# A change to a kernel

A Trainium2 kernel in raw Bass. Each change is traced through the code before it is run; then its result is given, and at the end why.

## The inputs

From the reference program:

~~~python
kernel_name = 'mk_gnn_preln_d2_gnn_r32_e39a25'
~~~

The reference program's inputs, by name, type and shape:

~~~text
x: float32 [3125, 128]
src: int32 [103125]
dst: int32 [103125]
edge_attr_64: float32 [103125, 64]
L0_gnn_W1: float32 [128, 256]
L0_gnn_a_src1: float32 [256]
L0_gnn_a_dst1: float32 [256]
L0_gnn_b1: float32 [256]
L0_gnn_W2: float32 [256, 128]
L0_gnn_a_src2: float32 [128]
L0_gnn_a_dst2: float32 [128]
L0_gnn_b2: float32 [128]
L1_gnn_W: float32 [128, 128]
L1_gnn_att_src: float32 [128]
L1_gnn_att_dst: float32 [128]
L1_gnn_bias: float32 [128]
L1_gnn_We: float32 [64, 128]
L1_gnn_be: float32 [128]
~~~

## The kernel

This version passes the check below. Parts that the changes do not touch are left out, as marked.

~~~python
from collections import namedtuple
from contextlib import ExitStack
import concourse.bass as bass
from concourse import mybir
def gat_stack_kernel(nc, x, edges, apart, W1, a_src1, a_dst1, b1, W2, a_src2, a_dst2, b2,
                     W3, a_src3, a_dst3, b3, out):
    fp32, bf16 = mybir.dt.float32, mybir.dt.bfloat16
    i32, u8, fp8 = mybir.dt.int32, mybir.dt.uint8, mybir.dt.float8e3
    ALU, ACT, AX = mybir.AluOpType, mybir.ActivationFunctionType, mybir.AxisListType
    MAX_OVER_PARTITIONS = bass.bass_isa.ReduceOp.max
    N, D = x.shape
    E = edges.shape[0]
# ... lines 13 to 15 left out
    T = N // P
# ... lines 17 to 30 left out
    NC = T // CT
    CD = CT * P
    CW = CD // WQ
    RING = 8
# ... lines 35 to 43 left out
    LARGEST = 3.4028234663852886e38
# ... lines 45 to 60 left out
    with ctx:
# ... lines 62 to 72 left out
        scratch = sb("scratch", [128, SCRATCH])
# ... lines 74 to 133 left out
        r_src = [sb(f"r_src{i}", [P, T]) for i in range(2)]
# ... lines 135 to 143 left out
        ga = [gathered[:, :, :].rearrange("p g e -> p (g e)").bitcast(fp32)[:, i * CD:(i + 1) * CD] for i in range(2)]
# ... lines 145 to 169 left out
        slot = [ring[s % RING if s < T - 1 else RING] for s in range(T)]
# ... lines 171 to 293 left out
        over_done = sem("over_done")
        rowmax_ok = sem("rowmax_ok")
        first_max = sem("first_max")
# ... lines 297 to 307 left out
        careful_extg = sem("careful_extg")
        careful_scal = sem("careful_scal")
        kappa_one = sem("kappa_one")
        arrived = sem("arrived")
        x_again = sem("x_again")
        y_ready = sem("y_ready")
        careful_y = sem("careful_y")
        out_done = sem("out_done")
        rest_in = sem("rest_in")
        rest_e = sem("rest_e")
        rest_mx = sem("rest_mx")
        rest_p = sem("rest_p")
        rest_pe = sem("rest_pe")
        Steps = namedtuple("Steps", "top_done top_T top_max m_lin rows_ready pe_done raw_ready raw_used z_lin rz_ready "
                                    "x_ready ln_lin ln_stats ln_pool ln_ready g_ready feat_T feat_sb h1_ps h1_half "
                                    "h1_rest h1_sb new_ps new_sb res_lin")
        F = Steps(*(sem(name) for name in Steps._fields))
        K = Steps(*(sem("careful_" + name) for name in Steps._fields))
        N_WEIGHTS, N_CONSTS, KEY_STEPS = 15, 8, 9
        LAYERS = 3
        Q = LAYERS * NC
        AHEAD = 2
        PASS_AHEAD = 6
        EARLY_TILES = 15
        LATE = 20
        FEATS = tuple((t, min(t + 4, T)) for t in range(0, T, 4))
        OWN = ((), (15, 18, 20, 22), (1, 4, 7, 10, 13, 15, 18, 20, 22), (1, 5, 9, 13, 16, 19, 22), (0, 2, 4, 7, 10, 12, 14, 16, 18, 20, 22))
        KEYS_TILE = 4
        FEAT_AT = tuple(KEYS_TILE + 2 + r for r in range(len(FEATS)))
        EXT_AT = FEAT_AT[-1] + 3
        OVER_AT = EXT_AT + 2
        EXPS_AT = OVER_AT + 1
        SECOND = 0
        EARLY_AT, EARLY_TO = EXPS_AT + 4, NT - 4
        EARLY = {t: [] for t in range(NT)}
        for n_ in range(T + SECOND):
            EARLY[EARLY_AT + n_ * (EARLY_TO - EARLY_AT) // (T + SECOND)].append((n_ // T, n_ % T))
        MOVE_AT = max(t for t in range(NT) if any(q == 0 for q, s in EARLY[t])) + 1
        def slot_left(p):
            last = T + p - RING - (1 if p < RING else 0)
            return 1 + max(t for t in EARLY if divmod(last, T) in EARLY[t])
        AHEAD_OF_LAYERS = {t: [p for p in range(SECOND, SECOND + PASS_AHEAD) if p not in OWN[1] and t == slot_left(p)]
                           for t in range(NT + 1)}
        B2_AT = (4, 8, 10, 14, 16)
        ODD = tuple(range(3, T, 2))
        MORE = (0, 6, 12, 18, 22)
        TURN_MORE = (20, 22)
        At = namedtuple("At", "tops chain kappa z stats pool pe act rest_pe rest_act")
        CAREFUL = (At(1, (3, 4, 5, 6), 6, (8, 9, 10), None, (14,), (12, 15, 21), (14, 17, 23), 18, 20),
                   At(1, (3, 4, 5, 6), 6, (8, 9, 10), (13, 14), (14, 19), (18, None, 21), (16, 20, 23), None, None),
                   At(1, (3, 4, 5, 6), 6, (8, 9, 10), None, (14, 17, 20), (None,) * 3, (None,) * 3, None, None))
        FIRST_LAYER = (None,
                       At(14, (15, 15, 16, 16), 16, (17, 17, 18), None, (23,), (21, 23, 27), (23, 25, 29), 25, 27),
                       At(10, (11, 11, 12, 12), 12, (13, 13, 14), None, (20,), (17, 20, 25), (19, 22, 27), 22, 24),
                       At(4, (5, 5, 6, 6), 6, (7, 7, 8), None, (16,), (13, 16, 22), (15, 18, 24), 19, 21))
        USUAL = (At(1, (3, 4, 5, 6), 6, (8, 9, 10), None, (14,), (12, 15, 21), (14, 17, 23), 18, 20),
                 At(1, (2, 2, 3, 3), 4, (4, 4, 4), (9, 9), (11, 15), (15, None, 17), (14, 16, 19), None, None),
                 At(1, (3, 4, 5, 6), 6, (8, 9, 10), None, (14, 17, 20), (None,) * 3, (None,) * 3, None, None))
        BEFORE_LAST = (At(1, (3, 4, 5, 6), 6, (8, 9, 10), None, (14,), (12, 14, 19), (13, 16, 21), 17, 18),
                       At(1, (2, 2, 3, 3), 4, (4, 4, 4), (9, 9), (11, 15), (15, None, 17), (14, 16, 19), None, None))
        TURN = (At(None, (1, 1, 2, 2), 3, (3, 3, 3), None, (11,), (7, 9, 13), (9, 12, 15), 11, 13),
                At(None, (1, 1, 2, 2), 3, (3, 3, 3), (8, 8), (11, 15), (13, None, 15), (13, 14, 16), None, None))
        EXPS = {(0, 0): 1, (1, 0): 2, (1, EARLY_TILES): 3, (1, LATE): 4, (2, 0): 5, (2, EARLY_TILES): 6, (2, LATE): 7}
        EXT_NO = (1, 2, 4)
        LINES = {(0, 0): 1, (1, 0): 2, (1, EARLY_TILES): 3, (2, 0): 4, (2, EARLY_TILES): 5}
        HALVES = ((0, 3), (3, CT))
        def turn(q):
            return q and q % NC == 0
        def spread_tops(q, k0, k1, s0, s1):
            return tuple((s0 + (k - k0) * (s1 - s0) // (k1 - k0), q, k) for k in range(k0, k1))
        AFTER = T
        FIRST_TOPS = (None,
                      spread_tops(0, AHEAD, T, 0, 13) + spread_tops(1, 0, 10, 14, 25) + spread_tops(1, 10, 14, AFTER, AFTER),
                      spread_tops(1, 14, T, 0, 10) + spread_tops(2, 0, 17, 10, 25) + spread_tops(2, 17, 21, AFTER, AFTER),
                      spread_tops(2, 21, T, 0, 4) + spread_tops(3, 0, T, 4, 24) + spread_tops(4, 0, AHEAD, AFTER, AFTER))
        def pool_tiles(q):
            if q < len(OWN):
                return tuple(s for s in range(T) if s not in OWN[q])
            if q < NC:
                return ODD
# ... lines 388 to 394 stand in the diff
            L = (q - 1) // NC
            if q < len(FIRST_LAYER):
                return FIRST_LAYER[q]
            return TURN[L] if turn(q) else BEFORE_LAST[L] if q % NC == NC - 1 and L < 2 else USUAL[L]
        def in_odd(k, q=None):
            if q in (1, 2):
                return k % 2 == 1 and not any(at_ == AFTER and (c, k) == (q, k_) for at_, c, k_ in FIRST_TOPS[q])
            return k >= AHEAD and k % 2 == 1
        LAST_ODD = max(k for k in range(T) if in_odd(k))
        def tops_before_rows(q):
            if q in (2, 3):
                c, k = min((c, k) for at_, c, k in FIRST_TOPS[q - 1] if at_ == AFTER)
                return c * (T + 1) + k
            return q * (T + 1) if q > 1 else 0
        def top_at(q, k):
            if turn(q) and k >= LATE:
                return (21, 21, 22, 22, 23)[k - LATE]
            return (k - AHEAD) * (T - 4) // (T - 1 - AHEAD)
        def join_at(q):
            return top_at(q, T - 1) if turn(q) else top_at(q, T - 1) + 1
        def rows_at(q):
            return 23 if turn(q) else 22
# ... lines 417 to 423 stand in the diff
            return pool_no(q, s) - act_no(q, s)
        def prod_no(q, s):
            return q * T + s - pool_no(q, s)
        def pass_at(q, s):
            if turn(q) and s >= LATE:
                return q * T + 20 + (s - LATE) // 2
            if q and turn(q - 1) and s < PASS_AHEAD:
                return q * T + max(s - PASS_AHEAD, LATE + 2 - T)
            return q * T + s - PASS_AHEAD
        def slot_free(n):
            s = n % T
            return n - RING if s < RING else n - (RING - 1) if s < T - 1 else n - (T - 1)
        block = ctx.enter_context(nc.Block())
        @block.sync
        def _(sp):
            sp.dma_start(sample_i[:, :], apart[0, :, :]).then_inc(edges_in, 16)
            sp.dma_start(w1[:, :], W1).then_inc(weights_in, 16)
            sp.dma_start(w2[:, :, 0:D], W2.rearrange("(k p) f -> p k f", p=128)).then_inc(weights_in, 16)
            sp.dma_start(w3[:, 0:D], W3).then_inc(weights_in, 16)
            for k in range(KH):
                sp.dma_start(b1c[:, k:k + 1], b1[128 * k:128 * (k + 1)].unsqueeze(1)).then_inc(weights_in, 16)
            for i, a in enumerate((a_src1, a_dst1)):
                for k in range(KH):
                    sp.dma_start(av1[:, k, i:i + 1], a[128 * k:128 * (k + 1)].unsqueeze(1)).then_inc(weights_in, 16)
            for v, pair in ((av2, (a_src2, a_dst2)), (av3, (a_src3, a_dst3))):
                for i, a in enumerate(pair):
                    sp.dma_start(v[:, i:i + 1], a.unsqueeze(1)).then_inc(weights_in, 16)
            sp.dma_start(b2r[:, :], b2.unsqueeze(0).broadcast_to([P, D])).then_inc(weights_in, 16)
            sp.dma_start(b3r[:, :], b3.unsqueeze(0).broadcast_to([P, D])).then_inc(weights_in, 16)
            sp.wait_ge(first_in, 16)
            sp.dma_start(xr[:, :, :], x_v).then_inc(x_in, 16)
            sp.wait_ge(gather_in, 16 * (WG - 1))
            sp.wait_ge(x_in, 16)
            sp.dma_start(edge_sb[:, :, :], edges.rearrange("(p k) c -> p k c", p=P)).then_inc(edges_in, 16)
            sp.wait_ge(edges_in, 32)
            def store(c):
                sp.wait_ge(y_ready, c + 1)
                sp.dma_start(out_v[:, c * CT:(c + 1) * CT, :], xr[:, c * CT:(c + 1) * CT, :]).then_inc(out_done, 16)
            def write_lines(L, t0, t1):
                sp.wait_ge(g_done, LINES[L, t0])
                sp.dma_start(g_d[L, t0 * P:t1 * P].rearrange("(t p) -> p t", p=P), g_row[L % 2][:, t0:t1],
                             allow_slow_non_contiguous=True).then_inc(lines_stored, 16)
            def ga_load(q):
                L, c = q // NC, q % NC
                sp.wait_ge(lines_stored, 16 * LINES[L, 0 if L == 0 or c < EARLY_TILES // CT else EARLY_TILES])
                if q > 1:
                    sp.wait_ge(over_done, act_no(q - 1, 0))
                    sp.wait_ge(first_max, max_no(q - 1, 0))
                if q:
                    sp.wait_ge(ga_loaded, 16 * q)
                sp.dma_start(ga[q % 2], g_d[L, c * CD:(c + 1) * CD].unsqueeze(0).broadcast_to([P, CD])
                             ).then_inc(ga_loaded, 16)
            def write_extremes(e):
                sp.wait_ge(ext_ready, e + 1)
                sp.dma_start(ext_d[e, :].rearrange("(p i) -> p i", i=2), ext[:, :]).then_inc(ext_out, 16)
            def spread_extremes(e):
                sp.wait_ge(ext_out, 16 * (e + 1))
                sp.dma_start(ext_rows, ext_d[e, :].unsqueeze(0).broadcast_to([P, 2 * P])).then_inc(ext_in, 16)
            def chunk(q):
                L, c = q // NC, q % NC
                for s in range(T):
                    if s == 0 and q and q < Q - 1 and c < NC - 1:
                        ga_load(q + 1)
                    if c == NC - 1 and L < LAYERS - 1:
                        if s == 1:
                            write_extremes(2 * L + 1)
                        if s == 3:
                            spread_extremes(2 * L + 1)
                        if s == 9:
                            write_lines(L + 1, 0, EARLY_TILES)
                        if s == 16:
                            ga_load(q + 1)
                    if turn(q):
                        if s == LATE:
                            write_extremes(2 * L)
                        if s == T - 1:
                            spread_extremes(2 * L)
                    if L and c == 1 and s == 1:
                        write_lines(L, EARLY_TILES, T)
                    if L == LAYERS - 1 and c and s == 22:
# ... lines 504 to 509 left out
            for q in range(Q):
# ... lines 511 to 544 left out
        def _(pool):
# ... lines 546 to 571 left out
                g.tensor_scalar(r, var, EPS, None, ALU.add).then_inc(S.ln_pool, 1)
                pool.wait_ge(S.ln_pool, n + 1)
                g.tensor_tensor(r, r, half, ALU.pow).then_inc(S.ln_pool, 1)
                g.tensor_scalar(nb, mean, -1.0, None, ALU.mult).then_inc(S.ln_pool, 1)
                pool.wait_ge(S.ln_pool, n + 3)
                g.tensor_tensor(nb, nb, r, ALU.mult).then_inc(S.ln_ready, 1)
            def late_keys():
                hi, lo, dl, ok, tmp, src, dst = (plane[:, 1:WG, :] for plane in (k_hi, k_lo, k_dl, k_ok, k_tmp, src_i, dst_i))
                pool.wait_ge(gather_in, 16 * (WG - 1))
                g.tensor_copy(dl, dst).then_inc(key_lin, 1)
                g.tensor_copy(lo, src).then_inc(key_lin, 1)
                pool.wait_ge(key_lin, 1)
                g.tensor_tensor(dl, dl, win_base[:, 1:WG].unsqueeze(2).broadcast_to([P, WG - 1, SLOTS]),
                                ALU.subtract).then_inc(key_lin, 1)
                pool.wait_ge(key_lin, 2)
                g.tensor_scalar(hi, lo, 1.0 / P, -0.5 + 0.5 / P, ALU.mult, ALU.add).then_inc(key_lin, 1)
                pool.wait_ge(key_lin, 3)
                g.tensor_scalar(ok, dl, float(WQ - 1), 0.0, ALU.min, ALU.max).then_inc(clamp_ok, 1)
                pool.wait_ge(key_lin, 4)
                g.tensor_scalar(hi, hi, MAGIC, 1.0, ALU.add, ALU.mult).then_inc(key_lin, 1)
                pool.wait_ge(key_lin, 5)
                g.tensor_scalar(hi, hi, -MAGIC, 1.0, ALU.add, ALU.mult).then_inc(key_lin, 1)
                pool.wait_ge(key_lin, 6)
                g.tensor_scalar(tmp, hi, -float(P), 0.0, ALU.mult, ALU.add).then_inc(key_lin, 1)
                g.tensor_scalar(hi, hi, float(WQ), 1.0, ALU.mult, ALU.add).then_inc(key_lin, 1)
                pool.wait_ge(key_lin, 7)
                g.tensor_tensor(lo, lo, tmp, ALU.add).then_inc(late_ok, 1)
                pool.wait_ge(key_lin, 8)
                g.tensor_tensor(hi, hi, dl, ALU.add).then_inc(key_lin, 1)
                pool.wait_ge(key_lin, 9)
                pool.wait_ge(inside_ok, 1)
                g.tensor_tensor(hi, hi, ok, ALU.mult).then_inc(late_ok, 1)
            late_keys()
            pool.wait_ge(F.ln_stats, 1)
            norm_scalars(F, mv[:, :, 1], mv[:, :, 0], rstd[:, :], nbias[:, :], neghalf[:, :], 0)
            def normalise_first(r):
                t0, t1 = FEATS[r]
                h, by = hA[:, t0:t1, 0:D], [P, t1 - t0, D]
                g.tensor_tensor(h, xr[:, t0:t1, :], rstd[:, t0:t1].unsqueeze(2).broadcast_to(by), ALU.mult).then_inc(key_lin, 1)
                pool.wait_ge(key_lin, KEY_STEPS + 2 * r + 1)
                g.tensor_tensor(h, h, nbias[:, t0:t1].unsqueeze(2).broadcast_to(by), ALU.add).then_inc(key_lin, 1)
                pool.wait_ge(key_lin, KEY_STEPS + 2 * r + 2)
                g.tensor_scalar(h, h, LARGEST, 0.0, ALU.min, ALU.max).then_inc(g0_ready, 1)
            pool.wait_ge(before_sum, 1)
            pool.wait_ge(F.ln_ready, 1)
            for r in range(len(FEATS)):
                normalise_first(r)
            def scalars(L):
                most, least = extg[L % 2][:, 0:1], extg[L % 2][:, 1:2]
                high, low = wide_ext[L % 2][:, 0:1], wide_ext[L % 2][:, 1:2]
                width, margin = spread[L % 2][:, 0:1], spread[L % 2][:, 1:2]
                n = 5 * L
                pool.wait_ge(extg_ready, L + 1)
                g.tensor_tensor(width, most, least, ALU.add).then_inc(scal_lin, 1)
                g.tensor_scalar(sigma[L % 2][:, :], most, least, (1.0 - SLOPE) / 2, ALU.subtract,
                                ALU.mult).then_inc(scal_lin, 1)
                pool.wait_ge(scal_lin, n + 1)
                g.tensor_scalar(margin, width, 0.5 if L else 0.0, None, ALU.mult).then_inc(scal_lin, 1)
                pool.wait_ge(scal_lin, n + 3)
                g.tensor_scalar(wide_ext[L % 2][:, :], extg[L % 2][:, :], margin, None, ALU.add).then_inc(scal_lin, 1)
                pool.wait_ge(scal_lin, n + 4)
                g.tensor_scalar(tau_a[:, :], low, 0.3, None, ALU.mult).then_inc(scal_lin, 1)
                pool.wait_ge(scal_lin, n + 5)
                g.tensor_scalar(tau[L % 2][:, :], high, -0.7, tau_a[:, :], ALU.mult, ALU.add).then_inc(sig_ready, 1)
            def units(L, t0, t1):
                g.tensor_scalar(a_unit[L % 2][:, t0:t1], ab[L][:, t0:t1, 0], wide_ext[L % 2][:, 1:2], 1.0 / UNIT,
                                ALU.add, ALU.mult).then_inc(unit_ready, 1)
            def cuts(L, t0, t1):
                g.tensor_scalar(b_cut[L % 2][:, t0:t1], ab[L][:, t0:t1, 1], wide_ext[L % 2][:, 1:2], 1.0 - SLOPE,
                                ALU.min, ALU.mult).then_inc(cut_ready, 1)
            def backs(L, t0, t1, n):
                if t0 == 0:
                    pool.wait_ge(sig_ready, L + 1)
                    g.tensor_tensor(shift[L % 2][:, :], sigma[L % 2][:, :], tau[L % 2][:, :], ALU.add).then_inc(back_lin, 1)
                g.tensor_scalar(b_low[L % 2][:, t0:t1], ab[L][:, t0:t1, 1], wide_ext[L % 2][:, 1:2], None, ALU.subtract)
                pool.wait_ge(cut_ready, n + 1)
                g.tensor_tensor(b_rest[:, t0:t1], ab[L][:, t0:t1, 1], b_cut[L % 2][:, t0:t1],
                                ALU.subtract).then_inc(back_lin, 1)
                pool.wait_ge(back_lin, n + 1 + (L + 1))
                g.tensor_scalar(back_of[L % 2][:, t0:t1], b_rest[:, t0:t1], shift[L % 2][:, :], None,
# ... lines 652 to 662 stand in the diff
                    pool.wait_ge(first_max, max_no(q, s) + 1)
                else:
                    pool.wait_ge(rowmax_ok, act_no(q, s) + 1)
                g.tensor_tensor(slot[s], slot[s], C5[:, q % NC, s, :], ALU.mult).then_inc(pool_done, 1)
            def scaled(S, q):
                pool.wait_ge(S.rz_ready, q + 1)
                pool.wait_ge(S.feat_T, min(q, NC))
                g.tensor_tensor(agg, raw[:, :, 0:D], rz[:, :].unsqueeze(2).broadcast_to([P, CT, D]),
                                ALU.mult).then_inc(S.raw_used, 1)
            def post(S, q, part, done):
                L, c = q // NC, q % NC
                xc = xr[:, c * CT:(c + 1) * CT, :]
                if L == 1 and part == 0:
                    scaled(S, q)
                    if S is F:
                        pool.wait_ge(b2_added, (c + 1) * CT)
                    pool.wait_ge(S.raw_used, q + 1)
                    g.tensor_tensor(xc, xc, agg, ALU.add).then_inc(S.x_ready, 1)
                elif L == 1:
                    pool.wait_ge(S.ln_stats, c + 2)
                    pool.wait_ge(S.g_ready, c)
                    norm_scalars(S, mvc[:, :, 1], mvc[:, :, 0], rstd[:, 0:CT], nbias[:, 0:CT], neghalf[:, 0:CT], c * 3 + 3)
                elif part == 0:
                    scaled(S, q)
                elif part == 1:
                    pool.wait_ge(S.raw_used, q + 1)
                    g.tensor_tensor(xc, xc, agg, ALU.add).then_inc(S.res_lin, 1)
                else:
                    pool.wait_ge(S.res_lin, c + 1)
                    g.tensor_tensor(xc, xc, b3r[:, :].unsqueeze(1).broadcast_to([P, CT, D]),
                                    ALU.add).then_inc(done, 1)
            def scale_tiles(L, t0):
                t1 = t0 + CT
                pool.wait_ge(exps_ready, EXPS[L, 0 if L == 0 or t0 < EARLY_TILES else t0])
                if L:
                    pool.wait_ge(F.pe_done, (L * NC - 1) * T + t1)
                else:
                    pool.wait_ge(keys_sb, 2 * WG)
                    pool.wait_ge(h_ones, 1)
                g.tensor_tensor(hB3[:, t0:t1, :], hA[:, t0:t1, :],
                                e_src[L % 2][:, t0:t1].unsqueeze(2).broadcast_to([P, CT, HW]),
                                ALU.mult).then_inc(y_scaled, 1)
            def last_bias():
                xc = xr[:, (NC - 1) * CT:T, :]
                pool.wait_ge(F.g_ready, NC)
                g.tensor_tensor(xc, xc, b3r[:, :].unsqueeze(1).broadcast_to([P, CT, D]), ALU.add).then_inc(b3_added, 1)
            pool.wait_ge(weights_in, 16 * N_WEIGHTS)
            backs(0, 0, T, 0)
            pool.wait_ge(g0_ready, len(FEATS))
            def second_bias(t):
                g.tensor_tensor(xr[:, t, :], xr[:, t, :], b2r[:, :], ALU.add).then_inc(b2_added, 1)
            def chunk(q):
                L, c = q // NC, q % NC
                for s in range(T):
                    if q and s in post_at(q).pool:
                        post(F, q - 1, post_at(q).pool.index(s), y_ready)
                    if c == NC - 1 and L < LAYERS - 1:
                        if s == 11:
                            scalars(L + 1)
                            pool.wait_ge(scal_lin, 5 * (L + 2))
                            cuts(L + 1, 0, EARLY_TILES)
                            units(L + 1, 0, EARLY_TILES)
                            backs(L + 1, 0, EARLY_TILES, 2 * L + 1)
                        if s in (17, 21, 23):
                            scale_tiles(L + 1, (17, 21, 23).index(s) * CT)
                    if turn(q):
                        if s == 3:
                            pool.wait_ge(F.new_sb, q - 1)
                            units(L, EARLY_TILES, LATE)
                        if s == 5:
                            scale_tiles(L, EARLY_TILES)
                        if s == LATE:
                            pool.wait_ge(F.new_sb, q)
                            cuts(L, EARLY_TILES, T)
                            units(L, LATE, T)
                            backs(L, EARLY_TILES, T, 2 * L)
                            scale_tiles(L, LATE)
                    if q == 0 and s % CT == 0:
                        scale_tiles(0, s)
                    if 0 < q < NC and s in B2_AT:
                        second_bias(q * CT + B2_AT.index(s))
                    if q == Q - 1 and s == 22:
                        last_bias()
                    if s in POOL_OF[q]:
# ... lines 747 to 750 left out
            for q in range(Q):
# ... lines 752 to 771 left out
        def _(dve):
# ... lines 773 to 925 left out
            def negative_r(L, t0, t1):
                dve.wait_ge(exps_ready, EXPS[L, t0])
                v.tensor_scalar(r_neg[L % 2][:, t0:t1], r_src[L % 2][:, t0:t1], -1.0, None, ALU.mult).then_inc(rneg_ready, 1)
# ... lines 929 to 1017 left out
            def product(q, s):
# ... lines 1019 to 1021 left out
                if turn(q) and s in FIRST_OWN[q]:
                    dve.wait_ge(exps_ready, EXPS[L, FIRST_OWN[q][s]])
                dve.wait_ge(F.rows_ready, q)
                v.scalar_tensor_tensor(slot[s].rearrange("p (t n) -> p t n", n=P), tiles(ROWU), r_src[L % 2][:, s:s + 1],
                                       C5[:, c, s, :].rearrange("p (t n) -> p t n", n=P),
                                       ALU.max, ALU.mult).then_inc(prod_done, 1)
            def next_top(q, k):
                L = q // NC
                if turn(q) and k in (0, EARLY_TILES, LATE):
# ... lines 1031 to 1038 left out
            def chunk(q):
                L, c = q // NC, q % NC
                for s in range(T):
                    if s not in POOL_OF[q]:
# ... lines 1043 to 1074 left out
                    if turn(q):
# ... lines 1076 to 1086 left out
                elif q < Q - 1:
                    for k in range(AHEAD):
                        next_top(q + 1, k)
            def last_result():
                q = Q - 1
                for part in range(4):
                    fast_maxima(q, part)
                dve.wait_ge(kappa_ready, Q)
                dve.wait_ge(b3_added, 1)
                dve.wait_ge(y_ready, NC - 1)
                for h, (t0, t1) in enumerate(HALVES):
                    z0, z, r, n = zk[:, 0, t0:t1], zk[:, 1, t0:t1], zk[:, 2, t0:t1], 3 * (q + h)
                    scale = kappa[:, (NC - 1) * CT + t0:(NC - 1) * CT + t1]
                    if h == 0:
                        dve.wait_ge(raw_half, Q)
                    else:
                        dve.wait_ge(F.raw_ready, Q)
# ... lines 1104 to 1112 left out
                    dve.wait_ge(F.rz_ready, Q + h)
# ... lines 1114 to 1124 left out
            for q in range(1, Q):
# ... lines 1126 to 1189 left out
            def rest_steps(q):
                with dve.If(dve.value_load(general[0:1, 0:1], min_val=0, max_val=1)):
                    with dve.Fori(0, T) as s:
                        dve.wait_ge(rest_e, q * T + s + 1)
                        v.tensor_tensor(side_c, slot[LEAD - 1], side_c, ALU.max).then_inc(rest_mx, 1)
                        dve.wait_ge(rest_mx, q * T + s + 1)
                        dve.wait_ge(rest_in, 16 * (q * T + s + 1))
                        v.scalar_tensor_tensor(slot[LEAD - 1], side_c, 2.0, rest_sb, ALU.min,
# ... lines 1198 to 1227 left out
            def careful_chunk(q):
# ... lines 1229 to 1240 left out
                for s in range(T):
                    A, B, n = slot[s], side, q * T + s
# ... lines 1243 to 1274 left out
        def _(act):
# ... lines 1276 to 1316 left out
            def exps_src(L, t0, t1):
                a = ab[L][:, t0:t1, 0]
                a_.activation(r_src[L % 2][:, t0:t1], a, ACT.Exp, bias=sigma[L % 2][:, :], scale=-(1.0 - SLOPE))
# ... lines 1320 to 1324 left out
            def first_negative_r():
                act.wait_ge(exps_ready, 1)
                a_.activation(r_neg[0][:, :], r_src[0][:, :], ACT.Copy, scale=-1.0).then_inc(rneg_ready, 1)
# ... lines 1328 to 1374 left out
                if q:
                    act.wait_ge(F.raw_used, q)
                if halves:
                    act.wait_ge(acc_half, q + 1)
                else:
                    act.wait_ge(F.pe_done, (q + 1) * T)
                a_.activation(raw[:, 0:3, :], acc3[0], ACT.Copy).then_inc(raw_half, 1)
                if halves:
                    act.wait_ge(F.pe_done, (q + 1) * T)
                a_.activation(raw[:, 3:CT, :], acc3[1], ACT.Copy).then_inc(F.raw_ready, 1)
            def factors(q):
                c = q % NC
                act.wait_ge(back_ready, q + 1)
                a_.activation(kappa[:, c * CT:(c + 1) * CT], back[:, :], ACT.Exp).then_inc(kappa_ready, 1)
            def row_maximum(q, s):
                L, c, n, A = q // NC, q % NC, q * T + s, slot[s]
                k = act_no(q, s)
                if s == min(p for p in POOL_OF[q] if not by_pool(q, p)):
                    act.wait_ge(ga_loaded, 16 * (q + 1))
                    if q == 0:
                        act.wait_ge(rneg_ready, 1)
                    if turn(q):
                        act.wait_ge(rneg_ready, 3 * L - 1)
                if turn(q) and s - 2 < EARLY_TILES <= s:
                    act.wait_ge(rneg_ready, 3 * L)
                if turn(q) and s - 2 < LATE <= s:
                    act.wait_ge(rneg_ready, 3 * L + 1)
                if n >= RING:
                    act.wait_ge(F.pe_done, slot_free(n))
                a_.activation(A, ga[q % 2], ACT.Relu, bias=r_neg[L % 2][:, s:s + 1]).then_inc(over_done, 1)
                act.wait_ge(over_done, k + 1)
                a_.activation(A, A, ACT.Identity, bias=r_src[L % 2][:, s:s + 1]).then_inc(rowmax_ok, 1)
            def count_stage():
                ahead = [p for p in POOL_OF[0] if not by_pool(0, p)]
                for t in range(NT):
                    if 0 < t - KEYS_TILE < WG:
                        copy_keys(t - KEYS_TILE)
                    if t == EXPS_AT:
                        act.wait_ge(sig_ready, 1)
                        exps_dst(0, 0, T)
                        exps_src(0, 0, T)
                        first_negative_r()
                    if t == MOVE_AT:
                        move_sums(0, True)
                    counts_out(t, 0)
                    if t - 1 in FEAT_AT:
                        attention_out(FEAT_AT.index(t - 1))
                    if t in FEAT_AT:
                        features_out(FEAT_AT.index(t))
                    counts_out(t, 1)
                    while ahead and (0, ahead[0]) in EARLY.get(t + 2, ()):
                        row_maximum(0, ahead.pop(0))
                    for p in AHEAD_OF_LAYERS[t]:
                        row_maximum(1, p)
                for p in AHEAD_OF_LAYERS[NT]:
                    row_maximum(1, p)
            def chunk(q):
                L, c = q // NC, q % NC
                for s in range(SECOND if q == 1 else 0, T):
                    if q:
                        if s == 0 and q > 1:
                            move_sums(q - 1, True)
                        if s == post_at(q).kappa:
                            factors(q - 1)
                        after_sums(F, q - 1, post_at(q), s)
                    if 1 < q <= len(FIRST_LAYER):
                        after_sums(F, q - 2, post_at(q - 1), s + T)
                    if c == NC - 1 and L < LAYERS - 1:
                        if s == 10:
                            act.wait_ge(sig_ready, L + 2)
                            exps_dst(L + 1, 0, EARLY_TILES)
                            exps_src(L + 1, 0, EARLY_TILES)
                        if s == T - 1:
                            act.wait_ge(F.new_sb, q)
                            exps_src(L + 1, EARLY_TILES, LATE)
                    if turn(q):
                        if s == post_at(q).act[2]:
                            act.wait_ge(F.new_sb, q)
                            exps_src(L, LATE, T)
                        if s == 22:
                            exps_dst(L, EARLY_TILES, T)
                    for i in (q, q + 1):
                        for p in POOL_OF[i] if i < Q else ():
                            if pass_at(i, p) == q * T + s:
                                row_maximum(i, p)
            count_stage()
            act.wait_ge(half_out[0], NT + 1)
            act.wait_ge(half_out[1], NT + 1)
            for q in range(1, Q):
                chunk(q)
            factors(Q - 1)
            move_sums(Q - 1, True)
            def exps(A, B, a, al, out_sem):
                a_.activation(A.rearrange("p (t n) -> p t n", n=P), tiles(ROWU), ACT.Exp, bias=a)
                a_.activation(B.rearrange("p (t n) -> p t n", n=P), tiles(ROWV), ACT.Exp,
                              bias=al).then_inc(out_sem, 1)
            def rest_steps(q):
                with act.If(act.value_load(general[0:1, 0:1], min_val=0, max_val=1)):
                    act.wait_ge(K.pe_done, q * T + LEAD)
                    with act.Fori(0, T) as s:
                        act.wait_ge(rest_pe, q * T + s + 1)
                        one = bass.ds(s, 1)
                        exps(slot[LEAD - 1], side_c, ab[q // NC][:, one, 0], a_leak[:, one], rest_e)
            def careful_sums(q):
                act.wait_ge(K.pe_done, (q + 1) * T)
                if q:
                    act.wait_ge(K.raw_used, q)
                a_.activation(raw[:, 0:3, :], acc3[0], ACT.Copy)
                a_.activation(raw[:, 3:CT, :], acc3[1], ACT.Copy).then_inc(K.raw_ready, 1)
            def careful_chunk(q):
                L, c = q // NC, q % NC
                act.wait_ge(K.rows_ready, q + 1)
                for s in range(T):
                    n = q * T + s
                    if n >= LEAD:
                        act.wait_ge(K.pe_done, n - (LEAD - 1))
                    if n:
                        act.wait_ge(p_ready, n)
                    exps(slot[s], side, ab[L][:, s, 0:1], a_leak[:, s:s + 1], e_ready)
                    if c:
                        if s == 3:
                            careful_sums(q - 1)
                        after_sums(K, q - 1, CAREFUL[L], s)
                    if s == LEAD - 1:
                        rest_steps(q)
            def careful():
                act.drain().then_inc(arrived, 1)
                act.wait_ge(arrived, 5)
                act.wait_ge(K.ln_ready, 1)
                for t in range(T):
                    last = a_.activation(hA[:, t, 0:D], xr[:, t, :], ACT.Relu, bias=nbias[:, t:t + 1],
                                         scale=rstd[:, t:t + 1])
                last.then_inc(careful_g0, 1)
                act.wait_ge(careful_g0, 1)
                act.wait_ge(h_ones, 1)
                for L in range(LAYERS):
                    if L:
                        act.wait_ge(K.new_sb, L * NC)
                        act.wait_ge(K.pe_done, L * NC * T)
                    a_.activation(hB3[:, :, :], hA[:, :, :], ACT.Copy).then_inc(h_copied, 1)
                    for c in range(NC):
                        careful_chunk(L * NC + c)
                    careful_sums(L * NC + NC - 1)
                    for s in range(T):
                        after_sums(K, L * NC + NC - 1, CAREFUL[L], s)
            act.wait_ge(mode_ready, 1)
            with act.If(act.value_load(slow[0:1, 0:1], min_val=0, max_val=1)):
                careful()
        @block.tensor
        def _(pe):
            mm, tr = nc.tensor.matmul, nc.tensor.transpose
            pe.wait_ge(start_lin, 1)
            pe.wait_ge(consts, N_CONSTS)
            mm(ps[0:P, DIF:DIF + NS], step_up, sampled[:, :], start=True, stop=True).then_inc(steps_ps, 1)
            pe.wait_ge(before_ok, 1)
            pe.wait_ge(steps_sb, 1)
            for g in range(WG):
                last = mm(ps[0:P, CNT + 32 * g:CNT + 32 * g + NS + 1], after_first[:, P * g:P * (g + 1)], steps,
                          start=True, stop=True)
            last.then_inc(before_sum, 1)
            for i, key in enumerate((k_lo, k_hi)):
                pe.wait_ge(keys_ok, i + 1)
                for k in range(KC):
                    n = KEYS0[i] + 128 * k
                    last = tr(ps[0:128, n:n + P], key[:, 0, 128 * k:128 * (k + 1)], ident[0:P, 0:P])
                last.then_inc(keys_T, 1)
            pe.wait_ge(weights_in, 16 * N_WEIGHTS)
# ... lines 1542 to 1629 left out
            def last_products(q):
                for t0, t1 in ((0, 3), (3, CT)):
                    for s in (T - 2, T - 1):
                        for t in range(t0, t1):
                            last = mm(ps[0:P, acc_at(t):acc_at(t) + HW], slot[s][:, P * t:P * (t + 1)],
# ... lines 1635 to 1689 left out
            def first_block(q, s):
# ... lines 1691 to 1693 left out
                if s < T - 2:
                    products(slot[s], hB3[:, s, :], F.pe_done, s == 0, False, q if s == 0 else 0)
# ... lines 1696 to 1711 left out
            def chunk(q):
                L, c = q // NC, q % NC
                for s in range(SECOND if q == 1 else 0, T):
                    if s in POOL_OF[q]:
# ... lines 1716 to 1720 left out
                    if s < T - 2:
                        products(slot[s], hB3[:, s, :], F.pe_done, s == 0, False, q if s == 0 else 0)
                    elif s == T - 1:
                        if q == Q - 1:
# ... lines 1725 to 1734 left out
                    if s == rows_at(q) and q < Q - 1:
# ... lines 1736 to 1743 left out
            for q in range(1, Q):
# ... lines 1745 to 1774 left out
            def rest_steps(q):
                with pe.If(pe.value_load(general[0:1, 0:1], min_val=0, max_val=1)):
                    with pe.Fori(0, T) as s:
                        pe.wait_ge(rest_p, q * T + s + 1)
                        products(slot[LEAD - 1], hB3[:, bass.ds(s, 1), :].rearrange("p o f -> p (o f)"),
                                 rest_pe, False, False)
            def careful_chunk(q):
# ... lines 1782 to 1794 left out
                for s in range(T):
                    pe.wait_ge(p_ready, q * T + s + 1)
                    products(slot[s], hB3[:, s, :], K.pe_done, False, s == T - 1)
# ... lines 1798 to 1838 left out
~~~

## The check

Each version is built for the chip and then run in the instruction-level simulator with its race detector on. The run must end, and the outputs must be finite and agree with the reference within bounds. A version can fail by a data race, a semaphore race, a deadlock, NaN or inf, wrong values, a read of memory that it has not written, or a refusal by the build. The simulator fills memory that was never written with NaN and refuses most reads of bytes that still belong to an earlier tile. The race detector takes semaphore waits and drains, with what follows from them, as order. Queue order serves between TensorE's matmuls and transposes, except in the row-tile case below; on another engine it does not order a compute instruction's write after an earlier compute instruction's read, whatever the distance. It also counts as data races, when nothing orders them, two engines on one PSUM bank and 32-partition quadrant, reads included; two matmuls from different row tiles of one tiling mode into one bank and quadrant; and two Pool instructions in which different Q7 cores both read or both write the same 16 partitions, the cores being counted from each operand's start partition. A wait on an engine's compute instruction covers its earlier compute instructions. Most reads of SBUF or PSUM bytes last written under another tensor's name are refused, padding included.

## Change 1, to the kernel above

~~~diff
--- before.py
+++ after.py
@@ -388,7 +388,10 @@
             if turn(q):
                 return tuple(sorted(ODD + TURN_MORE))
             return tuple(sorted(ODD + MORE[(1 if q < 2 * NC else 0):]))
-        POOL_OF = tuple(pool_tiles(q) for q in range(Q))
+        ALONE = ((7, 18), (4, 20), (4, 20))
+        def alone(q):
+            return ALONE[q // NC] if q > 1 and not turn(q) else ()
+        POOL_OF = tuple(tuple(sorted(pool_tiles(q) + alone(q))) for q in range(Q))
         FIRST_OWN = {q: {min(s for s in range(t, T) if s not in POOL_OF[q]): t for t in (0, EARLY_TILES, LATE)}
                      for q in range(NC, Q, NC)}
         def post_at(q):
@@ -417,7 +420,7 @@
         def pool_no(q, s):
             return sum(len(POOL_OF[i]) for i in range(q)) + sum(1 for i in POOL_OF[q] if i < s)
         def by_pool(q, s):
-            return q == 0 and not (s % 4 == 3 and s < 16) or q == 1 and s < SECOND
+            return q == 0 and not (s % 4 == 3 and s < 16) or q == 1 and s < SECOND or s in alone(q)
         def act_no(q, s):
             return sum(1 for i in range(q + 1) for k in POOL_OF[i] if (i, k) < (q, s) and not by_pool(i, k))
         def max_no(q, s):
@@ -652,11 +655,11 @@
                                 ALU.subtract).then_inc(back_low, 1)
             def first_maximum(q, s):
                 n = q * T + s
-                if s == 0:
+                if s == min(p for p in POOL_OF[q] if by_pool(q, p)):
                     pool.wait_ge(ga_loaded, 16 * (q + 1))
                 if n >= RING and n != T - 1:
                     pool.wait_ge(F.pe_done, slot_free(n))
-                g.tensor_scalar(slot[s], ga[q], LARGEST, r_src[0][:, s:s + 1], ALU.min, ALU.max).then_inc(first_max, 1)
+                g.tensor_scalar(slot[s], ga[q % 2], LARGEST, r_src[q // NC % 2][:, s:s + 1], ALU.min, ALU.max).then_inc(first_max, 1)
             def block_product(q, s):
                 if by_pool(q, s):
                     first_maximum(q, s)
~~~

### Trace

1. The diff by hunk.
   - Hunk 1 adds `ALONE` and `alone(q)`, and appends `alone(q)` to `pool_tiles(q)` before sorting into `POOL_OF`.
   - Hunk 2 makes `by_pool` true for `s in alone(q)`, which moves those maxima from ScalarE to Pool. It alters the counts `act_no` and `max_no`.
   - Hunk 3 changes `first_maximum`: the tile that waits on `ga_loaded`, the buffer `ga[q % 2]`, and the scalar `r_src[q // NC % 2]`. It writes `slot[s]` and increments `first_max`.

2. Sizes. `HALVES` and the five-entry tuple `(21, 21, 22, 22, 23)[k - LATE]` with `LATE = 20` give T = 25 and CT = 5, so NC = 5 and Q = 15. `turn(q)` holds for 5 and 10. Thus `alone` is (7, 18) for q = 2, 3, 4, and (4, 20) for q = 6–9 and 11–14.

3. Are the added tiles new to each chunk?
   - For q = 2, `OWN[2]` is (1, 4, 7, 10, 13, 15, 18, 20, 22). Tiles 7 and 18 were DVE tiles, so they are added once.
   - For q = 4, `OWN[4]` holds 7 and 18, so they are added once.
   - For q = 6–9 and 11–14, the tiles come from `ODD` and the even `MORE` = (0, 6, 12, 18, 22). Tiles 4 and 20 are in neither.
   - For q = 3, `OWN[3]` is (1, 5, 9, 13, 16, 19, 22). Since `q < len(OWN)` (3 < 5), `pool_tiles(3)` is every tile outside it, and that already includes 7 and 18.
   - `tuple(sorted(pool_tiles(q) + alone(q)))` does not remove duplicates. `POOL_OF[3]` therefore has 7 twice and 18 twice.

4. Do the duplicates matter? The chunk loop tests `if s in POOL_OF[q]`, so each tile runs once. The counters do not: `pool_no` uses `len(POOL_OF[i])` and `sum(1 for i in POOL_OF[q] if i < s)`, so it counts 7 twice for any s above 7 in chunk 3. `act_no` skips `by_pool` tiles, hence skips both copies. The remaining quantity, `pool_no(q, s) - act_no(q, s)`, is `max_no`, and it becomes one too large after tile 7.

5. Run Pool by hand. Let M be the `first_max` increments of chunk 0, with `SECOND = 0` giving none in chunk 1.
   - Chunk 2: tile 7 has `max_no` = M and waits M+1 after its own increment; tile 18 waits M+2. Both are met.
   - Chunk 3, tile 7: no duplicate lies below 7, so `max_no(3, 7)` = M+2. The wait is M+3 and the increment reaches M+3.
   - Chunk 3, tile 18: `max_no(3, 18)` = M+2+2 = M+4. The code after `first_maximum` is `pool.wait_ge(first_max, max_no(q, s) + 1)`, so it waits for M+5. Tile 18's increment makes the total M+4.

6. Could another increment supply M+5? The printed incrementer of `first_max` is the `tensor_scalar` in `first_maximum`, called from Pool's `block_product`. The next would be chunk 4, tile 7, which lies behind this same wait on Pool's queue. Pool waits for itself, on every schedule.

7. Other effects of the same duplicates. `prod_no` is `q * T + s - pool_no(q, s)`, one too small for chunk 3 tiles after 7 and two too small for those after 18. A TensorE wait built on it for DVE tile 9 could then pass one product early, a possible race on `slot[9 % 8]`. TensorE's wait lines, 1716 to 1720, are left out, so that order cannot be settled here. `ga_load(5)` also asks `first_max` for two more than chunks 0–3 give.

8. Remaining places.
   - `ga[q % 2]` matches `ga_load`, and the new `ga_loaded` wait falls on the first Pool maximum: tile 0 in chunk 0, then 7 or 4.
   - The operand is a legal SBUF `tensor_scalar` with a `[P, 1]` pointer scalar. The Trainium skill on VectorE describes such operands; for GpSimd it bars only PSUM, and none is used.
   - `r_src[L % 2]` is written by `exps_src`. In layer 1, tile 20's column is written during the turn chunk 5, before chunk 6. Pool's earlier `scale_tiles(L, LATE)` waits `EXPS[L, LATE]`, which covers that write if `exps_ready` counts it.
   - `slot[s]` reuse is guarded by `F.pe_done` at `slot_free(n)`: for n = 57, 57 − 8 = 49.
   - The same-engine pass from maximum to product keeps the `first_max` wait; the Trainium skill on GPSIMD asks for such a wait only where another core's partitions are read.

9. Weighing. The printed lines make Pool's wait at chunk 3, tile 18 unreachable by one count, which is certain. An early product read is possible and may even come sooner in time, but it depends on unseen lines. The forecast is that the run never ends.

Verdict before the run: it deadlocks (chance of passing: 3 in 100).

### Result

The version failed with a data race.

~~~text
RaceCondition: Single-core race (core 0)
WRITE(scratch) without proper synchronization with prior op WRITE(scratch) which is Activation instruction #185, but this WRITE is only synchronized with Activation instructions through #184.
Prior Instruction I-7962 : ACT Activation wait:S[pe_done]>=49 out=[dt.float32@scratch_set+12567:[[13960, 125], [1, 625]]] in=[dt.float32@gathered_set:[[2560, 125], [1, 625]], dt.float32@r_neg0_set+7:[[25, 125], [1, 1]], 1, 0] func=ActivationFunctionType.Relu  update:S[over_done]++1
Current Instruction I-624 :  PL TensorScalarPtr wait:S[pe_done]>=49 out=[dt.float32@scratch_set+12567:[[13960, 125], [1, 625]]] in=[dt.float32@gathered_set:[[2560, 125], [1, 625]], 340282346638528860000000000000000000000, dt.float32@r_src0_set+7:[[25, 125], [1, 1]]] op0=AluOpType.min reverse0=False op1=AluOpType.max reverse1=False apply_transpose=False is_tensor_scalar_addr=False is_scalar_tensor_tensor=False is_tensor_tensor_scan=False negate_second_output=False  update:S[first_max]++1
~~~

## Trying a fix

Two engines fill one slot with nothing between them. The prior write is ScalarE's `Relu` in `row_maximum(2, 7)`: column 7 of `r_neg0`, `ga[0]`, and `pe_done >= 49`, which is `slot_free(57)`. The current write is Pool's `first_maximum(2, 7)`: column 7 of `r_src0`, the same address and the same wait. ScalarE's `chunk` calls `row_maximum(i, p)` for every `p in POOL_OF[i]` and never asks `by_pool`; the change's `or s in alone(q)` makes Pool compute tile 7 as well. A repair must leave each maximum one owner, so ScalarE's loop needs the filter that `count_stage` applies to chunk 0; `act_no` already assumes it. Separately, `POOL_OF[3]` lists 7 and 18 twice, since `pool_tiles(3)` holds them; that makes `max_no` too large and needs removing too.

~~~diff
--- before.py
+++ after.py
@@ -392,5 +392,5 @@
         def alone(q):
             return ALONE[q // NC] if q > 1 and not turn(q) else ()
-        POOL_OF = tuple(tuple(sorted(pool_tiles(q) + alone(q))) for q in range(Q))
+        POOL_OF = tuple(tuple(sorted(set(pool_tiles(q) + alone(q)))) for q in range(Q))
         FIRST_OWN = {q: {min(s for s in range(t, T) if s not in POOL_OF[q]): t for t in (0, EARLY_TILES, LATE)}
                      for q in range(NC, Q, NC)}
@@ -1459,5 +1459,5 @@
                     for i in (q, q + 1):
                         for p in POOL_OF[i] if i < Q else ():
-                            if pass_at(i, p) == q * T + s:
+                            if pass_at(i, p) == q * T + s and not by_pool(i, p):
                                 row_maximum(i, p)
             count_stage()
~~~

ScalarE now issues exactly the maxima that `act_no` counts, so its waits on `over_done` match and Pool alone fills the moved tiles. With 7 and 18 listed once in chunk 3, each Pool wait on `first_max` equals its own increment, and `ga_load` asks for reachable counts. `pe_done` guards slot reuse, and `sig_ready` orders Pool's old reads of `r_src` before its rewrite. The remaining risk is a left-out wait that relied on ScalarE's order or on the old tile split. Chance of passing: 84 in 100.

The patched version passed the check.

The pass confirms that with both hunks in place the race is gone and the check finds no other failure, the left-out waits included; the patched version was not run on a chip. The patch cures the fault: the filter removes ScalarE's second write and adds no wait. Neither hunk was run alone, so the need for `set` rests on the arithmetic. All of the change's moves to Pool stay; in chunk 3 tiles 7 and 18 move from ScalarE, and none from VectorE. No other printed place needs mending.

## Why change 1 failed

The check's rule decides: queue order joins nothing across engines. For the slot both writers wait only for TensorE's count, and neither waits for the other. The Trainium skill's architecture overview calls unsynchronised access by independent engines a real hazard. Before the change `by_pool` was false for every q ≥ 1 (`SECOND = 0`), so the unfiltered loop was right. The hazard is real on a chip: ScalarE's Relu or its in-place Identity can land late and overwrite or shift Pool's maximum or product.

The trace in hindsight. Step 8 failed: "`slot[s]` reuse is guarded by `F.pe_done`" was accepted without asking which engines write the slot. That wait orders each writer after TensorE, not after the other writer of the same tile. Step 1 said that hunk 2 moves those maxima from ScalarE to Pool, and so took ScalarE to skip `by_pool` tiles. Step 4's "each tile runs once" holds for Pool's test `if s in POOL_OF[q]` but not for ScalarE: its loop walks the tuple itself, so it would issue chunk 3's repeated tiles twice.

The duplicate arithmetic of steps 3 to 6 stands on the code: Pool at chunk 3, tile 18 would wait for M+5 with M+4 increments. No run showed that hang, since the race in chunk 2 was reported first. Step 9 forecast the hang as the outcome; the one race it allowed for was a different one, an early product read.

The patched version does not have this second fault. Its `set` drops the repeats, so chunk 3 counts tiles 7 and 18 once each, and Pool's wait at tile 18 is M+4, which its own increment meets.

To carry over. When a change moves work from one engine to another through a predicate, check every loop that issues that work for the predicate, the old owner's loop included. A wait shared by both writers orders neither after the other.
